# A change to a kernel

A Trainium2 kernel in raw Bass. Each change is traced through the code before it is run; then its result is given, and at the end why.

## The inputs

From the reference program:

~~~python
kernel_name = 'mk_prb_d1_jaxref_r4_2a484f'
_drawn_inputs = setup_inputs
def setup_inputs(seed: int=0):
    np.random.seed(seed)
    _w = jnp.asarray
    def _L0_attn_setup():
        import jax, jax.numpy as jnp
        import numpy as np
        N_HEADS = 16
        D_MODEL = 256
        SEQ_LEN = 512
        BATCH = 4
        key = jax.random.key(seed)
        k1, k2, k3 = jax.random.split(key, 3)
        std = 1.0 / np.sqrt(D_MODEL)
        x = jax.random.normal(k1, (BATCH, SEQ_LEN, D_MODEL), dtype=jnp.float32)
        w_qkv = std * jax.random.normal(k2, (D_MODEL, 3 * D_MODEL), dtype=jnp.float32)
        w_o = std * jax.random.normal(k3, (D_MODEL, D_MODEL), dtype=jnp.float32)
        return {'x': x, 'w_qkv': w_qkv, 'w_o': w_o}
    _L0_attn_in = _L0_attn_setup()
    def _L0_ffn_setup():
        import jax, jax.numpy as jnp
        import numpy as np
        B, T, C, E, K, CAP, H = (8, 512, 256, 8, 2, 1024, 1024)
        key = jax.random.key(seed)
        ks = jax.random.split(key, 6)
        s = 0.02
        return {'x': jax.random.normal(ks[0], (B, T, C), jnp.float32), 'rw1': s * jax.random.normal(ks[1], (C, H), jnp.float32), 'rb1': jnp.zeros((H,), jnp.float32), 'rw2': s * jax.random.normal(ks[2], (H, E), jnp.float32), 'rb2': jnp.zeros((E,), jnp.float32), 'ew1': s * jax.random.normal(ks[3], (E, C, H), jnp.float32), 'eb1': jnp.zeros((E, H), jnp.float32), 'ew2': s * jax.random.normal(ks[4], (E, H, C), jnp.float32), 'eb2': jnp.zeros((E, C), jnp.float32)}
    _L0_ffn_in = _L0_ffn_setup()
    _d = {'L0_attn_x': _L0_attn_in['x'], 'L0_attn_w_qkv': _L0_attn_in['w_qkv'], 'L0_attn_w_o': _L0_attn_in['w_o'], 'L0_ffn_rw1': _L0_ffn_in['rw1'], 'L0_ffn_rb1': _L0_ffn_in['rb1'], 'L0_ffn_rw2': _L0_ffn_in['rw2'], 'L0_ffn_rb2': _L0_ffn_in['rb2'], 'L0_ffn_ew1': _L0_ffn_in['ew1'], 'L0_ffn_eb1': _L0_ffn_in['eb1'], 'L0_ffn_ew2': _L0_ffn_in['ew2'], 'L0_ffn_eb2': _L0_ffn_in['eb2']}
    _x0 = _d['L0_attn_x']
    _d['L0_attn_x'] = jax.random.normal(jax.random.fold_in(jax.random.key(seed), 1), (8, 1024, 256), dtype=_x0.dtype)
    del _x0
    return _d
def setup_inputs(seed=0):
    import zlib
    import numpy as np
    out = dict(_drawn_inputs(seed))
    spreads = {'L0_ffn_rb1': (0.0, 0.1),
     'L0_ffn_rb2': (0.0, 0.1),
     'L0_ffn_eb1': (0.0, 0.423),
     'L0_ffn_eb2': (0.0, 0.1)}
    factors = {}
    for name, (base, spread) in spreads.items():
        noise = np.random.default_rng([zlib.crc32(name.encode()), seed]).standard_normal(out[name].shape)
        drawn = base * np.exp(spread * noise) if base else spread * noise
        out[name] = jnp.asarray(drawn.astype(out[name].dtype))
    for name, factor in factors.items():
        out[name] = (out[name] * factor).astype(out[name].dtype)
    return out
~~~

## The kernel

This version passes the check below. Parts that the changes do not touch are left out, as marked.

~~~python
from contextlib import ExitStack
import concourse.bass as bass
from concourse import mybir
F32 = mybir.dt.float32
F32R = mybir.dt.float32r
BF16 = mybir.dt.bfloat16
U32 = mybir.dt.uint32
I32 = mybir.dt.int32
ALU = mybir.AluOpType
ACT = mybir.ActivationFunctionType
AX = mybir.AxisListType.X
P = 128
BIG = 1.0e30
EPS = 1e-5
PARTS = 3
TERMS_Q = (0, 0, 0, 1, 1, 2)
TERMS_K = (0, 1, 2, 0, 1, 0)
def layer_kernel(nc, x, w_qkv, w_o, rw1, rb1, rw2, rb2, ew1, eb1, ew2, eb2, out):
    B, T, C = x.shape
    N = B * T
    H = rw1.shape[1]
    E = rw2.shape[1]
    CAP = 1024
    NH, DH = 16, 16
    KC = C // P
    MH = H // P
    BLK = 512
    TB = BLK // P
    HG = 4
    NG = NH // HG
    U = B * NG
    KT = T // P
    NT = len(TERMS_Q)
    KR = NT * DH
    ROW = 272
    TOKC, PVC = C, C + 4
    CH = 256
    assert (C, H, E, T, B) == (256, 1024, 8, 1024, 8) and N // BLK == 2 * B
    acc = nc.dram_tensor("acc", (N + P, C), F32).ap()
    disp = nc.dram_tensor("disp", (E * CAP, ROW), F32).ap()
    qkd = nc.dram_tensor("qk_parts", (B, 2, PARTS, 2, C, 512), BF16).ap()
    vhd = nc.dram_tensor("v_ones", (B, NG, P, KT, HG * 32), F32).ap()
    ctx = ExitStack()
    with ctx:
        def sb(name, shape, dt=F32, stack=ctx):
            return stack.enter_context(nc.sbuf_tensor(name, shape, dt))
        def sem(name):
            return ctx.enter_context(nc.semaphore(name))
# ... lines 49 to 52 left out
        before = sb("before", [P, P], BF16)
# ... lines 54 to 58 left out
        RB = 8 * MH
        phase = sem("phase")
        qs = [sb(f"qs{i}", [P, 2, HG, 512], BF16) for i in range(2)]
        ks = [sb(f"ks{i}", [P, 2, HG, 512], BF16) for i in range(4)]
        wstage = sb("wstage", [P, 2048])
        mxA = [sb(f"mxA{i}", [P, HG, 4]) for i in range(2)]
# ... lines 65 to 67 left out
        banks = [ctx.enter_context(nc.psum_tensor(f"bank{i}", [P, 512], F32)) for i in range(8)]
# ... lines 69 to 72 left out
        brow = sb("brow", [9 * MH, P], stack=p1)
        rw1h = sb("rw1h", [P, KC, H], F32R, p1)
        rw1l = sb("rw1l", [P, KC, H], F32R, p1)
        wqh = sb("wqh", [P, KC, 3 * C], F32R, p1)
        wql = sb("wql", [P, KC, 3 * C], F32R, p1)
        rw2p = sb("rw2p", [P, MH, 32], F32, p1)
        rb2b = sb("rb2b", [P, E], F32, p1)
        fill = sb("fill", [P, 8, ROW], F32, p1)
        xb = [sb(f"xb{i}", [P, TB, C], F32, p1) for i in range(2)]
        xn = [sb(f"xn{i}", [P, TB, ROW], F32, p1) for i in range(2)]
        xTh = [sb(f"xTh{i}", [P, KC, BLK], F32R, p1) for i in range(2)]
        xTl = [sb(f"xTl{i}", [P, KC, BLK], F32R, p1) for i in range(2)]
        hT = sb("hT", [P, MH, BLK], F32, p1)
        ltp = sb("ltp", [P, BLK], F32, p1)
        qst = [sb(f"qst{i}", [P, PARTS, BLK], BF16, p1) for i in range(4)]
        res = [sb(f"res{i}", [P, BLK], F32, p1) for i in range(4)]
        vst = sb("vst", [P, TB, NH, 32], F32, p1)
        stats = sb("stats", [P, TB, 6], F32, p1)
        mv = sb("mv", [P, TB, 2], F32, p1)
        veps = sb("veps", [P, TB], F32, p1)
        rstd = sb("rstd", [P, TB], F32, p1)
        minus_half = sb("minus_half", [P, TB], F32, p1)
        small = {n: sb(n, [P, TB, E], F32, p1) for n in
                 ("lg", "lg2", "eq", "oh0", "oh1", "cand", "pv0", "pv1", "iota8", "slotbase", "place", "over", "sel0", "sel1")}
        one = {n: sb(n, [P, TB], F32, p1) for n in
               ("top0", "top1", "f0", "f1", "gap", "egap", "den2", "w0", "w1", "tokf")}
        m8 = sb("m8", [P, TB, E], BF16, p1)
        msum = sb("msum", [P, E], F32, p1)
        carry = sb("carry", [P, E], BF16, p1)
        slotf = [sb(f"slotf{i}", [P, 2, TB], F32, p1) for i in range(2)]
        slots = [sb(f"slot{i}", [P, 2 * TB], U32, p1) for i in range(2)]
        p1.close()
        p2 = ctx
        qs += [sb(f"qs{i}", [P, 2, HG, 512], BF16, p2) for i in (2, 3)]
        vh = [sb(f"vh{i}", [P, KT, HG, 32], F32, p2) for i in range(2)]
        pt = [sb(f"pt{i}", [P, HG, 512], F32, p2) for i in range(2)]
        att = [sb(f"att{i}", [P, 512], F32, p2) for i in range(2)]
        attc = sb("attc", [P, KC, T], F32, p2)
        atth = sb("atth", [P, KC, T], F32R, p2)
        attl = sb("attl", [P, KC, T], F32R, p2)
        den = sb("den", [P, 512], F32, p2)
        rden = sb("rden", [P, 512], F32, p2)
        rsum = sb("rsum", [P, 16], F32, p2)
        nmr = sb("nmr", [16, P], F32, p2)
        mparts = [sb(f"mparts{i}", [16, PARTS, P], BF16, p2) for i in range(2)]
        w1h = sb("w1h", [P, 2048], F32R, p2)
        w1l = sb("w1l", [P, 2048], F32R, p2)
        w2h = sb("w2h", [P, 2048], F32R, p2)
        w2l = sb("w2l", [P, 2048], F32R, p2)
        ebias = sb("ebias", [P, MH], F32, p2)
        eb2b = sb("eb2b", [P, C], F32, p2)
        xd = [sb(f"xd{i}", [P, 2, ROW], F32, p2) for i in range(2)]
        dTh = sb("dTh", [P, KC, CH], F32R, p2)
        dTl = sb("dTl", [P, KC, CH], F32R, p2)
        hf = [sb(f"hf{i}", [P, 2, CH], F32, p2) for i in range(2)]
        hh = sb("hh", [P, MH, CH], F32R, p2)
        hl = sb("hl", [P, MH, CH], F32R, p2)
        eo = [sb(f"eo{i}", [P, C], F32, p2) for i in range(2)]
        wob = [sb(f"wob{i}", [P, 2, C], F32, p2) for i in range(2)]
        tok = [sb(f"tok{i}", [P, 2], U32, p2) for i in range(2)]
        wgt = [sb(f"wgt{i}", [P, 2], F32, p2) for i in range(2)]
        s_load = sem("small_loads")
        s_rw1 = sem("rw1_loaded")
        s_wq = sem("wqkv_loaded")
        s_accx = sem("acc_holds_x")
        s_fill = sem("disp_filled")
        c_pool = sem("constants_by_pool")
        sum4_step = sem("sum4_step")
        c_dve = sem("constants_by_dve")
        c_bias = sem("bias_transposed")
        x_ready = [sem(f"x_ready{i}") for i in range(2)]
        var_ready = sem("variance_ready")
        rstd_ready = sem("rstd_ready")
        ln_done = sem("ln_done")
        xT_ready = sem("xT_ready")
        hi_done = sem("hi_done")
        lo_done = sem("lo_done")
        g_ready = sem("g_ready")
        g_act = sem("g_act")
        g_dve = sem("g_dve")
        b1_done = sem("first_part_done")
        b2_done = sem("second_part_done")
        split_done = sem("parts_done")
        q_stored = [sem(f"q_stored{i}") for i in range(4)]
        v_stored = sem("v_stored")
        l_ready = sem("logit_parts_ready")
        lt_done = sem("logit_parts_read")
        s_ready = sem("logits_ready")
        m_ready = sem("choice_ready")
        p_ready = sem("places_ready")
        p_read = sem("places_read")
        gap_ready = sem("gap_ready")
        e_done = sem("gap_exp_done")
        slot_ready = sem("slot_ready")
        scat = [sem(f"scattered{i}") for i in range(2)]
        dstep = sem("dve_step")
        pool_passed, dve_passed, sp_passed = sem("pool_passed"), sem("dve_passed"), sem("sp_passed")
        qk_ready = [sem(f"qk_ready{i}") for i in range(4)]
        v_ready = [sem(f"v_ready{i}") for i in range(2)]
        s1_ready = sem("s1_ready")
        s1_max = sem("s1_max")
        mb_ready = sem("max_of_late_queries")
        mt_ready = sem("max_transposed")
        mn_ready = sem("max_negated")
        mp_step = sem("max_parts_step")
        mp_ready = sem("max_parts_ready")
        m_rows = [sem("max_rows_early"), sem("max_rows_late")]
        s2_ready = sem("s2_ready")
        exp_done = sem("exp_done")
        av_done = sem("av_done")
        den_ready = sem("den_ready")
        att_done = sem("att_done")
        att_moved = [sem(f"att_moved{i}") for i in range(2)]
        att_zero = sem("att_zeroed")
        att_hi = sem("att_hi")
        att_split = sem("att_split")
        f_ready = sem("f_ready")
        f_act = sem("f_act")
        f_dve = sem("f_dve")
        dhi_done = sem("dispatched_hi_done")
        tok_done = sem("token_rows_copied")
        h_hi = sem("h_hi_done")
        h_split = sem("h_split")
        w1_ld, w2_ld = sem("w1_loaded"), sem("w2_loaded")
        w1_hi, w2_hi = sem("w1_hi"), sem("w2_hi")
        w1_split, w2_split = sem("w1_split"), sem("w2_split")
        eb_ready = sem("expert_bias_ready")
        eb2_ld = sem("eb2_loaded")
        xd_ready = [sem(f"xd_ready{i}") for i in range(2)]
        eo_ready = sem("expert_rows_ready")
        added = sem("rows_added")
        s_out = sem("out_written")
        ringG = banks[0:4]
        bT = banks[4:6]
        bL, bR = banks[6], banks[7]
        GA, GD = 6, 8
        def g_end(g):
            if g < 8:
                return ("A", g // 2) if g % 2 == 0 else ("D", g // 2)
            return ("A", 4 + g - 8) if g < 10 else ("D", 4 + g - 10)
        def g_value(n, g):
            if g < 0:
                n, g = n - 1, g + 14
            who, k = g_end(g)
            return (g_act, (n + 2) * GA + k + 1) if who == "A" else (g_dve, (n + 2) * GD + k + 1)
        USES = []
        for g in range(NG):
# ... lines 220 to 224 left out
        FU = len(USES)
        FA = sum(e == "A" for _, _, e in USES)
        FD = FU - FA
        USE = {(g, k): n for n, (g, k, _) in enumerate(USES)}
        assert FU % 2 == 0
        def f_end(b, n):
            if n < 0:
                b, n = b - 1, n + FU
            who = USES[n][2]
            k = sum(USES[i][2] == who for i in range(n))
            return (f_act, (b + 1) * FA + k + 1) if who == "A" else (f_dve, (b + 1) * FD + k + 1)
        def f_full(b, g, k):
            return b * FU + USE[(g, k)] + 1
# ... lines 238 to 241 left out
        def f_bank(g, k):
            return ringF[USE[(g, k)] % 2]
        ADDS = [(g, k) for g, k, _ in USES if k[0] in "SW"]
        ADD = {gk: n for n, gk in enumerate(ADDS)}
        NA = len(ADDS)
        def add_done(b, n):
            return 16 + b * NA * 16 + 16 * (n + 1)
        STEP2 = [(0, k) for k in range(4)] + [(1, k) for k in range(8)]
        STEP1 = [(q, 0) for q in range(4)] + [(4, 0), (4, 1), (5, 0), (6, 0), (6, 1), (7, 0), (7, 1), (5, 1)]
        NS = 12
        APART = 1000
        BASE = {"T": (0, 1), "M1": (2, 2)}
        LONG = {**BASE, "H0": (4, 9), "H1": (10, 15), "H2": (16, 20), "M0": (21, 21), "H3": (22, 27)}
        SHORT = {**BASE, "H0": (4, 8), "H1": (9, 13), "H2": (14, 18), "M0": (19, 19), "H3": (20, 24)}
        SLOTS_G = [{**SHORT, "W0": (25, 28), "W1": (29, 32), "S0": (33, 40), "S1": (41, 47)},
# ... lines 257 to 259 left out
        WORK = {"T": 4, "M": 1, "H": 12, "S": 24, "W": 12}
        def slices(g, slot):
            got = []
            for k, (a, z) in SLOTS_G[g].items():
                if a <= slot <= z:
                    w, n = WORK[k[0]], z - a + 1
                    got.append((k, (slot - a) * w // n, (slot - a + 1) * w // n))
            return got
        def after(g, slot, kinds, lag):
            return [k for k, (a, z) in SLOTS_G[g].items() if k[0] in kinds and slot == z + lag]
        def att_value(b, gg, c):
            return 4 + 4 * b + {(0, 0): 2, (0, 1): 3, (1, 0): 4, (1, 1): 5}[gg, c]
        def next_blk(i, p):
            return (1, i) if p == 0 else (0, i + 1)
        block = ctx.enter_context(nc.Block())
        @block.sync
        def _(sp):
            for i in range(4):
                sp.sem_inc(q_stored[i], 16)
            sp.sem_inc(v_stored, 16)
            x_blk = x.rearrange("b (c t p) d -> (b c) p t d", t=TB, p=P)
            def load_x(blk, p):
                sp.dma_start(xb[p][:, :, :], x_blk[blk, :, :, :]).then_inc(x_ready[p], 16)
            load_x(0, 0)
            sp.dma_start(stage[:, :, :], rw1.rearrange("(k p) n -> p k n", p=P)).then_inc(s_rw1, 16)
            sp.dma_start(wqs[:, :, :], w_qkv.rearrange("(k p) n -> p k n", p=P)).then_inc(s_wq, 16)
            sp.dma_start(brow[0:8 * MH, :], eb1.rearrange("e (m p) -> (e m) p", p=P)).then_inc(s_load, 16)
            sp.dma_start(brow[8 * MH:9 * MH, :], rb1.rearrange("(m p) -> m p", p=P)).then_inc(s_load, 16)
            sp.dma_start(rb2b[:, :], rb2.rearrange("(a e) -> a e", a=1).to_broadcast([P, E])).then_inc(s_load, 16)
            sp.wait_ge(c_dve, 1)
            sp.dma_start(rw2p[:, :, 0:E], rw2.rearrange("(m p) e -> p m e", p=P)).then_inc(s_load, 16)
            sp.dma_start(wos[:, :, :], w_o.rearrange("(k p) n -> p k n", p=P)).then_inc(s_load, 16)
            for i in range(2):
                sp.wait_ge(scat[i], 16)
            sp.wait_ge(c_pool, 2)
            for a in range(E):
                sp.dma_start(disp[a * CAP:(a + 1) * CAP, :].rearrange("(n p) r -> p n r", p=P),
                             fill[:, :, :]).then_inc(s_fill, 16)
            with sp.Fori(0, B) as i:
                for p in range(2):
                    n = 2 * i + p
                    q, iq = next_blk(i, p)
                    sp.wait_ge(ln_done, n + 1)
                    load_x((n + 1) % (2 * B), q)
                    if p == 0:
                        sp.dma_start(acc[0:N, :].rearrange("(b t) d -> b t d", t=T)[i, :, :], x[i, :, :]
                                     ).then_inc(s_accx, 16)
                    s, v = g_value(n, 9)
                    sp.wait_ge(s, v)
                    for g in range(NG):
                        sp.dma_start(vhd[i, g, :, TB * p:TB * (p + 1), :],
                                     vst[:, :, HG * g:HG * (g + 1), :].rearrange("p t j e -> p t (j e)")
                                     ).then_inc(v_stored, 16)
                    for k in range(4):
                        sp.wait_ge(split_done, 4 + 4 * n + k + 1)
                        sp.dma_start(qkd[i, k // 2, :, p, P * (k % 2):P * (k % 2 + 1), :]
                                     .rearrange("a r t -> r a t"), qst[k][:, :, :]).then_inc(q_stored[k], 16)
            def load_stack(dst, which, terms, b, g, ready):
                for t, part in enumerate(terms):
                    sp.dma_start(dst[DH * t:DH * (t + 1), :, :, :].rearrange("r c j t -> r c (j t)"),
                                 qkd[b, which, part, :, HG * DH * g:HG * DH * (g + 1), :]
                                 .rearrange("c (d j) t -> d c (j t)", d=DH)).then_inc(ready, 16)
            def load_v(b, g, buf):
                sp.dma_start(vh[buf][:, :, :, :], vhd[b, g, :, :, :]).then_inc(v_ready[buf], 16)
            def load_disp(c, buf):
                sp.dma_start(xd[buf][:, :, :], disp.rearrange("(c s p) r -> c p s r", s=2, p=P)[c, :, :, :]
                             ).then_inc(xd_ready[buf], 16)
            def load_w1(e):
                sp.dma_start(wstage[:, :].rearrange("p (k n) -> p k n", k=KC),
                             ew1.rearrange("e (k p) n -> e p k n", p=P)[e, :, :, :]).then_inc(w1_ld, 16)
            def load_w2(e):
                sp.dma_start(wstage[:, :].rearrange("p (m n) -> p m n", m=MH),
                             ew2.rearrange("e (m p) n -> e p m n", p=P)[e, :, :, :]).then_inc(w2_ld, 16)
            for i in range(4):
                sp.wait_ge(q_stored[i], 16 + 16 * 2 * B)
            load_stack(ks[0], 1, TERMS_K, 0, 0, qk_ready[0])
            load_stack(qs[0], 0, TERMS_Q, 0, 0, qk_ready[0])
            load_w1(0)
            load_stack(ks[1], 1, TERMS_K, 0, 1, qk_ready[1])
            load_stack(qs[1], 0, TERMS_Q, 0, 1, qk_ready[1])
            sp.wait_ge(v_stored, 16 + 16 * 4 * 2 * B)
            sp.wait_ge(x_ready[0], 16 * (B + 1))
            sp.wait_ge(s_accx, 16 * B)
            for i in range(2):
                sp.wait_ge(scat[i], 16 + 128 * B)
            sp.sem_inc(phase, 1)
            sp.wait_ge(phase, 5)
            def store_max(u, h, g):
                sp.wait_ge(mp_ready, 1 + 2 * u + h + 1)
                for r in range(PARTS):
                    sp.dma_start(qs[g][KR + r:KR + r + 1, h, :, :]
                                 .rearrange("a j (t q) -> a (j t) q", q=P),
                                 mparts[h][:, r, :]).then_inc(m_rows[h], 16)
            def pack(b, g, c):
                u = NG * b + g
                sp.wait_ge(att_done, 2 + 2 * u + c + 1)
                sp.sem_inc(sp_passed, 1)
                sp.wait_ge(att_split, att_value(b - 1, g // 2, c))
                for j in range(HG):
                    row = DH * (HG * (g % 2) + j)
                    sp.dma_start(attc[row:row + DH, g // 2, 512 * c:512 * (c + 1)], att[c][32 * j:32 * j + DH, :]
                                 ).then_inc(att_moved[c], 16)
            load_v(0, 0, 0)
            load_disp(0, 0)
            store_max(0, 0, 0)
            sp.wait_ge(w1_split, 4)
            load_w2(0)
            with sp.Fori(0, B) as b:
                for g in range(NG):
                    u = NG * b + g
                    sp.wait_ge(av_done, 2 + NS * u)
                    load_v((b + (g + 1) // NG) % B, (g + 1) % NG, (g + 1) % 2)
                    g2 = (g + 2) % NG
                    b2 = (b + (g + 2) // NG) % B
                    load_stack(ks[g2], 1, TERMS_K, b2, g2, qk_ready[g2])
                    store_max(u, 1, g)
                    load_stack(qs[g2], 0, TERMS_Q, b2, g2, qk_ready[g2])
                    s, v = f_end(b, USE[(g - 1, "T")]) if g else f_end(b - 1, USE[(NG - 1, "T")])
                    sp.wait_ge(s, v)
                    load_disp((u + 1) % U, (g + 1) % 2)
                    if g == 0:
                        s, v = f_end(b - 1, USE[(NG - 1, "S1")])
                        sp.wait_ge(s, v)
                        sp.dma_start(eb2b[:, :], eb2[b, :].rearrange("(a n) -> a n", a=1).to_broadcast([P, C])
                                     ).then_inc(eb2_ld, 16)
                    if g == 1:
                        sp.wait_ge(w2_split, 4 * (b + 1))
                        load_w1((b + 1) % E)
                    pack(b, g, 0)
                    store_max(u + 1, 0, (g + 1) % NG)
                    if g == NG - 1:
                        sp.wait_ge(w1_split, 4 * (b + 2))
                        load_w2((b + 1) % E)
                    pack(b, g, 1)
            sp.wait_ge(added, 16 + 16 * (NA * B + 4))
            outf = out.rearrange("b t d -> (b t) d")
            for b in range(B):
                sp.dma_start(outf[T * b:T * (b + 1), :], acc[T * b:T * (b + 1), :]).then_inc(s_out, 16)
            sp.wait_ge(s_out, 16 * B)
            for i in range(4):
                sp.wait_ge(qk_ready[i], 192 * (B + (1 if i < 2 else 0)))
            sp.wait_ge(v_ready[0], 16 * (2 * B + 1))
            sp.wait_ge(xd_ready[0], 16 * (2 * B + 1))
            sp.wait_ge(w2_ld, 16 * (B + 1))
            sp.wait_ge(m_rows[0], 48 * (U + 2))
            for c in range(2):
                sp.wait_ge(att_moved[c], 64 * (U + 1))
        @block.gpsimd
        def _(pool):
            pool.sem_inc(split_done, 4)
            fi = fill[:, :, :].bitcast(I32)
            nc.gpsimd.memset(fill[:, :, :], 0.0).then_inc(c_pool, 1)
            pool.wait_ge(c_pool, 1)
            nc.gpsimd.iota(fi[:, :, TOKC:TOKC + 1], pattern=[[0, 8], [0, 1]], base=N, channel_multiplier=1
                           ).then_inc(c_pool, 1)
            nc.gpsimd.memset(ident[:, :], 0.0)
            nc.gpsimd.memset(identb[:, :], 0.0)
            nc.gpsimd.memset(mask_qk[:, :], 0.0)
            nc.gpsimd.memset(mask_kq[:, :], 0.0)
            nc.gpsimd.memset(before[:, :], 1.0)
            nc.gpsimd.memset(onesb[:, :], 1.0)
            nc.gpsimd.memset(sum4[:, :], 0.0)
            nc.gpsimd.memset(minus_half[:, :], -0.5)
            nc.gpsimd.iota(small["iota8"][:, :, :], pattern=[[0, TB], [1, E]], base=-E, channel_multiplier=0,
                           allow_small_or_imprecise_dtypes=True)
            nc.gpsimd.iota(small["slotbase"][:, :, :], pattern=[[0, TB], [CAP, E]], base=0, channel_multiplier=0,
                           allow_small_or_imprecise_dtypes=True)
            nc.gpsimd.iota(one["tokf"][:, :], pattern=[[P, TB]], base=0, channel_multiplier=1,
                           allow_small_or_imprecise_dtypes=True).then_inc(c_pool, 1)
            pool.wait_ge(c_pool, 3)
            for t in (ident, identb):
                nc.gpsimd.affine_select(out=t[:, :], in_=t[:, :], compare_op=ALU.not_equal, fill=1.0, base=0,
                                        pattern=[[-1, P]], channel_multiplier=1)
            nc.gpsimd.affine_select(out=mask_qk[:, :], in_=mask_qk[:, :], compare_op=ALU.is_ge, fill=-BIG, base=0,
                                    pattern=[[-1, P]], channel_multiplier=1)
            nc.gpsimd.affine_select(out=mask_kq[:, :], in_=mask_kq[:, :], compare_op=ALU.is_ge, fill=-BIG, base=0,
                                    pattern=[[1, P]], channel_multiplier=-1)
            nc.gpsimd.affine_select(out=before[:, :], in_=before[:, :], compare_op=ALU.is_gt, fill=0.0, base=0,
                                    pattern=[[1, P]], channel_multiplier=-1)
            for j in range(4):
                nc.gpsimd.affine_select(out=sum4[:, :], in_=sum4[:, :], compare_op=ALU.not_equal, fill=1.0,
                                        base=-32 * j, pattern=[[-1, E]], channel_multiplier=1).then_inc(sum4_step, 1)
                pool.wait_ge(sum4_step, j + 1)
            for i in range(4):
                o = nc.gpsimd.memset(ks[i][KR:KR + PARTS, :, :, :], 1.0)
            o.then_inc(sum4_step, 1)
            pool.wait_ge(sum4_step, 5)
            pool.sem_inc(c_pool, 1)
            pool.wait_ge(c_pool, 4)
            def inverse_deviation(n):
                pool.wait_ge(var_ready, n + 1)
                nc.gpsimd.tensor_tensor(rstd[:, :], veps[:, :], minus_half[:, :], ALU.pow).then_inc(rstd_ready, 1)
            for a, (lo, hi) in zip((scat[0], scat[1], added), ((0, 32), (32, 64), (64, 128))):
                pool.dma_start(acc[N + lo:N + hi, :], fill[lo:hi, 0, 0:C]).then_inc(a, 16)
            inverse_deviation(0)
            pool.wait_ge(s_fill, 16 * E)
            def settled():
                pool.sem_inc(pool_passed, 1)
            with pool.Fori(0, B) as i:
                for p in range(2):
                    n = 2 * i + p
                    inverse_deviation(n + 1)
                    for k in range(4):
                        pool.wait_ge(b2_done, 4 * n + k + 1)
                        nc.gpsimd.tensor_tensor(qst[k][:, 2, :], res[k][:, :], qst[k][:, 1, :],
                                                ALU.subtract).then_inc(split_done, 1)
                    pool.wait_ge(slot_ready, n + 1)
                    settled()
                    for k in range(2):
                        for t in range(TB):
                            nc.gpsimd.indirect_dma_start(
                                out=disp, out_offset=bass.IndirectOffsetOnAxis(
                                    ap=slots[p][:, TB * k + t:TB * k + t + 1], axis=0),
                                in_=xn[p][:, t, :], in_offset=None,
                                bounds_check=E * CAP - 1, oob_is_err=False).then_inc(scat[p], 16)
            for i in range(2):
                pool.wait_ge(scat[i], 16 + 128 * B)
            pool.wait_ge(added, 16)
            pool.drain().then_inc(phase, 1)
            pool.wait_ge(phase, 5)
            pool.sem_inc(mp_ready, 1)
            pool.sem_inc(h_split, 2)
            for h in range(2):
                pool.sem_inc(m_rows[h], 48)
            def low_w(e, i, hi_sem, done, wh, wl):
                pool.wait_ge(hi_sem, 4 * e + i + 1)
                q = slice(512 * i, 512 * (i + 1))
                nc.gpsimd.tensor_tensor(wl[:, q], wstage[:, q], wh[:, q].bitcast(F32), ALU.subtract).then_inc(done, 1)
            def low_att(b, gg, c):
                pool.wait_ge(att_hi, att_value(b, gg, c) - 4)
                q = slice(512 * c, 512 * (c + 1))
                nc.gpsimd.tensor_tensor(attl[:, gg, q], attc[:, gg, q], atth[:, gg, q].bitcast(F32), ALU.subtract
                                        ).then_inc(att_split, 1)
            def add_wo(b, r, prev):
                pool.wait_ge(added, prev)
                settled()
                pool.dma_start(acc[0:N, :].rearrange("(b k t p) c -> b k p t c", k=4, t=2, p=P)[b, r, :, :, :],
                               wob[r % 2][:, :, :], accum_op=ALU.add).then_inc(added, 16)
            def max_parts(u, h):
                M = 2 * u + h
                pool.wait_ge(m_rows[h], 48 * (u + 1))
                settled()
                nc.gpsimd.tensor_copy(mparts[h][:, 0, :], nm[:, :]).then_inc(mp_step, 1)
                pool.wait_ge(mp_step, 3 * M + 1)
                nc.gpsimd.tensor_tensor(nmr[:, :], nm[:, :], mparts[h][:, 0, :], ALU.subtract).then_inc(mp_step, 1)
                pool.wait_ge(mp_step, 3 * M + 2)
                settled()
                nc.gpsimd.tensor_copy(mparts[h][:, 1, :], nmr[:, :]).then_inc(mp_step, 1)
                pool.wait_ge(mp_step, 3 * M + 3)
                nc.gpsimd.tensor_tensor(mparts[h][:, 2, :], nmr[:, :], mparts[h][:, 1, :], ALU.subtract
                                        ).then_inc(mp_ready, 1)
            def part(b, g, k):
                u = NG * b + g
                if k[0] == "M":
                    s, v = f_end(b, USE[(g, k)])
                    pool.wait_ge(s, v)
                    if k == "M1":
                        max_parts(u, 1)
                    else:
                        max_parts(u + 1, 0)
                if k[0] == "H":
                    r = int(k[1])
                    pool.wait_ge(h_hi, 4 * u + r + 1)
                    nc.gpsimd.tensor_tensor(hl[:, 2 * r:2 * r + 2, :], hf[r % 2][:, :, :],
# ... lines 524 to 579 left out
        def _(act):
            act.sem_inc(g_act, 2 * GA)
            def high(k, n, q):
                act.wait_ge(xT_ready, n + 1)
                nc.scalar.activation(xTh[q][:, k, :], bT[k][:, :], ACT.Copy).then_inc(hi_done, 1)
# ... lines 585 to 588 left out
            with act.Fori(0, B) as i:
                for p in range(2):
                    n = 2 * i + p
                    q, iq = next_blk(i, p)
                    for m in range(0, 8, 2):
                        act.wait_ge(g_ready, 14 * n + m + 1)
                        nc.scalar.activation(hT[:, m, :], ringG[(14 * p + m) % 4][:, :], ACT.Relu,
                                             bias=biasT[:, RB + m:RB + m + 1]).then_inc(g_act, 1)
                    act.wait_ge(v_stored, 16 + 64 * n)
                    for k in range(2):
                        act.wait_ge(g_ready, 14 * n + 8 + k + 1)
                        nc.scalar.activation(vst[:, 2 * k:2 * k + 2, :, 0:DH],
                                             ringG[(14 * p + 8 + k) % 4][:, :].rearrange("p (t h d) -> p t h d", t=2, d=DH),
                                             ACT.Copy).then_inc(g_act, 1)
                    def second(k):
                        s, v = g_value(n, 10 + k)
                        act.wait_ge(s, v)
                        nc.scalar.activation(qst[k][:, 1, :], res[k][:, :], ACT.Copy).then_inc(b2_done, 1)
# ... lines 607 to 624 left out
            RS = 1.0 / float(C) ** 0.5
            def exps(u, s, j):
                c, kt = STEP2[s]
                nq = 512 * (c + 1) - max(P * kt, 512 * c)
                if j == 0:
                    act.wait_ge(av_done, NS * u + s + 1)
                act.wait_ge(s2_ready, 48 * u + 4 * s + j + 1)
                nc.scalar.activation(pt[s % 2][:, j, 0:nq], bS2[j % 2][:, 0:nq], ACT.Exp, scale=RS
                                     ).then_inc(exp_done, 1)
# ... lines 634 to 654 left out
            def high_att(b, gg, c, moved):
                act.wait_ge(att_moved[c], moved)
                q = slice(512 * c, 512 * (c + 1))
                nc.scalar.activation(atth[:, gg, q], attc[:, gg, q], ACT.Copy).then_inc(att_hi, 1)
            def high_h(b, g, k):
                r = int(k[1])
                s, v = f_end(b, USE[(g, k)])
                act.wait_ge(s, v)
                nc.scalar.activation(hh[:, 2 * r:2 * r + 2, :], hf[r % 2][:, :, :], ACT.Copy).then_inc(h_hi, 1)
            def high_w(e, i, ld, hi_sem, wh):
                act.wait_ge(ld, 16 * (e + 1))
                nc.scalar.activation(wh[:, 512 * i:512 * (i + 1)], wstage[:, 512 * i:512 * (i + 1)], ACT.Copy
                                     ).then_inc(hi_sem, 1)
# ... lines 668 to 697 left out
        def _(dve):
            chain = {"base": 0, "n": 0}
            def link(ins):
                chain["n"] += 1
                ins.then_inc(dstep, 1)
                dve.wait_ge(dstep, chain["base"] + chain["n"])
            dve.sem_inc(g_dve, 2 * GD)
            dve.sem_inc(ln_done, 1)
            dve.sem_inc(lt_done, 1)
# ... lines 707 to 732 left out
            def low(k, n, q):
                dve.wait_ge(hi_done, 2 * n + k + 1)
                nc.vector.tensor_tensor(xTl[q][:, k, :], bT[k][:, :], xTh[q][:, k, :].bitcast(F32), ALU.subtract
                                        ).then_inc(lo_done, 1)
            layer_norm(0, 0, 0)
            dve.wait_ge(c_bias, 1)
# ... lines 739 to 765 left out
            def bc(ap):
                return ap.rearrange("p (t a) -> p t a", a=1).to_broadcast([P, TB, E])
            with dve.Fori(0, B) as i:
                S_ = small
                chain["base"] = start + i * CHAIN1
                chain["n"] = 0
                for p in range(2):
                    n = 2 * i + p
                    q, iq = next_blk(i, p)
                    for m in range(1, 8, 2):
                        dve.wait_ge(g_ready, 14 * n + m + 1)
                        nc.vector.tensor_scalar(hT[:, m, :], ringG[(14 * p + m) % 4][:, :],
                                                biasT[:, RB + m:RB + m + 1], 0.0, ALU.add, ALU.max).then_inc(g_dve, 1)
                    layer_norm(n + 1, q, iq)
                    dve.wait_ge(l_ready, n + 1)
                    nc.vector.tensor_copy(ltp[:, :], bL[:, :]).then_inc(lt_done, 1)
                    def rest(k):
                        dve.wait_ge(b1_done, 4 * n + k + 1)
                        dve.wait_ge(split_done, 4 * n + k + 1)
                        nc.vector.tensor_tensor(res[k][:, :], ringG[(14 * p + 10 + k) % 4][:, :],
                                                qst[k][:, 0, :], ALU.subtract).then_inc(g_dve, 1)
                    rest(0)
                    rest(1)
# ... lines 789 to 844 left out
            def reduce(u, s, j, par):
                qt, kc = STEP1[s]
                nk = 512 if kc < qt // 4 else P * (qt % 4 + 1)
                dve.wait_ge(s1_ready, 48 * u + 4 * s + j + 1)
                dst = mxA[par][:, j, qt:qt + 1] if qt < 4 else mxB[par][:, j, qt - 4, kc:kc + 1]
                nc.vector.tensor_reduce(dst, bS1[j % 2][:, 0:nk], AX, ALU.max).then_inc(s1_max, 1)
            def late_max(u, par):
                dve.wait_ge(s1_max, APART + 2 + 48 * (u + 1))
                nc.vector.tensor_reduce(mxBr[:, :], mxB[par][:, :, :, :].rearrange("p j t k -> p (j t) k"), AX, ALU.max
                                        ).then_inc(mb_ready, 1)
            def attend(u, g, c, stage):
                D = 3 * (2 * u + c)
# ... lines 857 to 874 left out
            def part(b, g, k):
# ... lines 876 to 884 left out
                if k[0] == "M":
                    M = 2 * u + (1 if k == "M1" else 2)
# ... lines 887 to 930 left out
        def _(pe):
            mm = nc.tensor.matmul
            def pass3(dst, ah, al, bh, bl, t, first, last):
                a, b = ((ah, bh), (ah, bl), (al, bh))[t]
                return mm(dst, a, b, start=(first and t == 0), stop=(last and t == 2))
            def mm3(dst, ah, al, bh, bl, first, last):
                mm(dst, ah, bh, start=first, stop=False)
                mm(dst, ah, bl, start=False, stop=False)
                return mm(dst, al, bh, start=False, stop=last)
# ... lines 940 to 944 left out
            def transposes(n, q):
                pe.wait_ge(ln_done, n + 2)
                for k in range(KC):
                    for t in range(TB):
                        o = nc.tensor.transpose(bT[k][:, P * t:P * (t + 1)], xn[q][:, t, P * k:P * (k + 1)], ident[:, :])
                o.then_inc(xT_ready, 1)
            transposes(0, 0)
            pe.wait_ge(c_dve, 4)
            with pe.Fori(0, B) as i:
                for p in range(2):
# ... lines 955 to 957 left out
                    def free(g):
                        s, v = g_value(n, g - 4)
                        pe.wait_ge(s, v)
                        return ringG[(14 * p + g) % 4]
                    pe.wait_ge(lo_done, 2 * n + 2)
                    for m in range(MH):
                        dst = free(m)
# ... lines 965 to 985 left out
                    def qk_tile(k):
                        dst = free(10 + k)
                        for c in range(KC):
                            o = mm3(dst[:, :], wqh[:, c, P * k:P * (k + 1)], wql[:, c, P * k:P * (k + 1)],
                                    xh[:, c, :], xl[:, c, :], c == 0, c == KC - 1)
                        o.then_inc(g_ready, 1)
# ... lines 992 to 1012 left out
            def s1_chunk(u, s, j, g):
                qt, kc = STEP1[s]
                diag = kc == qt // 4
                nk = P * (qt % 4 + 1) if diag else 512
                pe.wait_ge(s1_max, APART + 48 * u + 4 * s + j + 1)
                bank = bS1[j % 2]
                o = mm(bank[:, 0:nk], qs[g][0:KR, qt // 4, j, P * (qt % 4):P * (qt % 4 + 1)], ks[g][0:KR, kc, j, 0:nk],
                       start=True, stop=True)
                if diag:
                    o = mm(bank[:, nk - P:nk], identb[:, :], mask_qk[:, :], start=False, stop=True, skip_group_check=True)
                o.then_inc(s1_ready, 1)
            def s2_chunk(u, s, j, g):
# ... lines 1025 to 1029 left out
                bank = bS2[j % 2]
                o = mm(bank[:, 0:nq], ks[g][0:KR + PARTS, kt // 4, j, P * (kt % 4):P * (kt % 4 + 1)],
                       qs[g][0:KR + PARTS, c, j, q0 - 512 * c:512],
                       start=True, stop=True)
                if diag:
                    o = mm(bank[:, 0:P], identb[:, :], mask_kq[:, :], start=False, stop=True, skip_group_check=True)
                o.then_inc(s2_ready, 1)
            def av_step(u, s, g):
                c, kt = STEP2[s]
                q0 = max(P * kt, 512 * c)
                nq = 512 * (c + 1) - q0
                pe.wait_ge(exp_done, 2 + 48 * u + 4 * s + 4)
                if kt == 0:
                    pe.wait_ge(att_done, 2 * u + c + 1)
                for j in range(HG):
                    o = mm(bAV[c][32 * j:32 * j + 32, q0 - 512 * c:512], vh[g % 2][:, kt, j, :], pt[s % 2][:, j, 0:nq],
                           start=(kt == 0), stop=True, tile_position=(0, 32 * j), skip_group_check=True)
                o.then_inc(av_done, 1)
            def wo_pass(dst, r, i):
                t, gg, n = i // 6, i // 3 % 2, i % 3
                ts = slice(P * (2 * r + t), P * (2 * r + t + 1))
                return pass3(dst[:, C * t:C * (t + 1)], atth[:, gg, ts], attl[:, gg, ts], woh[:, gg, :], wol[:, gg, :],
                             n, gg == 0, gg == KC - 1)
            def part(b, g, k, lo, hi):
                u = NG * b + g
                n = USE[(g, k)]
                dst = f_bank(g, k)
                r = int(k[1]) if len(k) > 1 else 0
                if lo == 0:
                    if k == "T":
                        pe.wait_ge(xd_ready[g % 2], 16 * (2 * b + g // 2 + 1))
                    if k == "M0":
                        pe.wait_ge(s1_max, APART + 2 + 48 * (u + 1) + 16)
                    if k == "M1":
                        pe.wait_ge(mb_ready, u + 1)
                    if k == "H0":
                        if g == 0:
                            pe.wait_ge(w1_split, 4 * (b + 1))
                        s, v = f_end(b, USE[(g, "T")])
                        pe.wait_ge(s, v)
                    if k == "S0" and g == 0:
                        pe.wait_ge(w2_split, 4 * (b + 1))
                    if k in ("W0", "W2"):
                        pe.wait_ge(att_split, att_value(b - 1, 1, r // 2))
                    s, v = f_end(b, n - 2)
                    pe.wait_ge(s, v)
                for i in range(lo, hi):
                    if k == "T":
                        c, st = i // 2, i % 2
                        o = nc.tensor.transpose(dst[:, CH * c + P * st:CH * c + P * (st + 1)],
                                                xd[g % 2][:, st, P * c:P * (c + 1)], ident[:, :])
                    elif k == "M0":
                        o = nc.tensor.transpose(dst[0:16, 0:P], mxA[(g + 1) % 2][:, :, :].rearrange("p j t -> p (j t)"),
                                                ident[:, :])
                    elif k == "M1":
                        o = nc.tensor.transpose(dst[0:16, 0:P], mxBr[:, :], ident[:, :])
                    elif k[0] == "H":
                        h, c, t = i // 6, i // 3 % 2, i % 3
                        m = 2 * r + h
                        w = slice(H * c + P * m, H * c + P * (m + 1))
                        o = pass3(dst[:, CH * h:CH * (h + 1)], w1h[:, w], w1l[:, w], dTh[:, c, :], dTl[:, c, :],
                                  t, c == 0, c == KC - 1)
                    elif k[0] == "S":
                        m, t = i // 3, i % 3
                        if k == "S0" and i % 6 == 0:
                            pe.wait_ge(h_split, 2 + 4 * u + m // 2 + 1)
                        ss = slice(P * r, P * (r + 1))
                        w = slice(C * m, C * (m + 1))
                        o = pass3(dst[:, 0:C], hh[:, m, ss], hl[:, m, ss], w2h[:, w], w2l[:, w], t, m == 0, m == MH - 1)
                    else:
                        o = wo_pass(dst, r, i)
                if hi == WORK[k[0]]:
                    o.then_inc(f_ready, 1)
            pe.wait_ge(g_act, (2 * B + 2) * GA - GA)
            pe.wait_ge(g_dve, (2 * B + 2) * GD - GD)
            pe.wait_ge(qk_ready[0], 192)
            for s in range(NS):
                for j in range(HG):
                    s1_chunk(0, s, j, 0)
                if s == 5:
                    pe.wait_ge(s1_max, APART + 2 + 16)
                    nc.tensor.transpose(bAV[1][0:16, 0:P], mxA[0][:, :, :].rearrange("p j t -> p (j t)"), ident[:, :]
                                        ).then_inc(mt_ready, 1)
            pe.wait_ge(phase, 5)
            with pe.Fori(0, B) as b:
                for g in range(NG):
                    u = NG * b + g
                    g1 = (g + 1) % NG
                    pe.wait_ge(qk_ready[g1], 192 * (b + 1 + (g + 1) // NG))
                    pe.wait_ge(v_ready[g % 2], 16 * (2 * b + g // 2 + 1))
                    pe.wait_ge(m_rows[0], 48 * (u + 2))
                    for slot in range(NS * HG):
                        s, j = slot // HG, slot % HG
                        if slot == 4 * HG:
                            pe.wait_ge(m_rows[1], 48 * (u + 2))
                        s2_chunk(u, s, j, g)
                        s1_chunk(u + 1, s, j, g1)
                        if j == 1 and s > 0:
                            av_step(u, s - 1, g)
                        for k, lo, hi in slices(g, slot):
                            part(b, g, k, lo, hi)
                    if g == NG - 1:
                        part(b, g, "S1", 0, 6)
                    av_step(u, NS - 1, g)
                    if g == NG - 1:
                        part(b, g, "S1", 6, WORK["S"])
            pe.wait_ge(att_split, att_value(B - 1, 1, 1))
            for r in range(4):
                s, v = f_end(B - 1, FU - 2 + r) if r < 2 else (f_act, (B + 1) * FA + r - 1)
                pe.wait_ge(s, v)
                for i in range(WORK["W"]):
                    o = wo_pass(ringF[r % 2], r, i)
                o.then_inc(f_ready, 1)
CHAIN1 = 48
_INS = ['L0_attn_x', 'L0_attn_w_qkv', 'L0_attn_w_o', 'L0_ffn_rw1', 'L0_ffn_rb1', 'L0_ffn_rw2', 'L0_ffn_rb2',
        'L0_ffn_ew1', 'L0_ffn_eb1', 'L0_ffn_ew2', 'L0_ffn_eb2']
_OUTS = [((8, 1024, 256), 'float32')]
def kernel(**inputs):
    import numpy as _np
    import concourse.bacc as _bacc
    from concourse import mybir as _mybir
    from concourse.bass_utils import run_bass_kernel_spmd as _run
    nc = _bacc.Bacc("TRN2", target_bir_lowering=False, num_devices=1)
    arrays, args = {}, []
    for name in _INS:
        a = _np.ascontiguousarray(inputs[name])
        arrays[f"in_{name}_dram"] = a
        args.append(nc.dram_tensor(f"in_{name}_dram", a.shape, _mybir.dt.from_np(a.dtype), kind="ExternalInput").ap())
    for i, (shape, dtype) in enumerate(_OUTS):
        dt = _mybir.dt.from_np(_np.dtype(dtype))
        args.append(nc.dram_tensor(f"out_{i}_dram", shape, dt, kind="ExternalOutput").ap())
    layer_kernel(nc, *args)
    r = _run(nc, [arrays], core_ids=[0])
    got = tuple(r.results[0][f"out_{i}_dram"] for i in range(len(_OUTS)))
    return got[0]
~~~

## The check

Each version is built for the chip and then run in the instruction-level simulator with its race detector on. The run must end, and the outputs must be finite and agree with the reference within bounds. A version can fail by a data race, a semaphore race, a deadlock, NaN or inf, wrong values, a read of memory that it has not written, or a refusal by the build. The simulator fills memory that was never written with NaN and refuses most reads of bytes that still belong to an earlier tile. The race detector takes semaphore waits and drains, with what follows from them, as order. Queue order serves between TensorE's matmuls and transposes, except in the row-tile case below; on another engine it does not order a compute instruction's write after an earlier compute instruction's read, whatever the distance. It also counts as data races, when nothing orders them, two engines on one PSUM bank and 32-partition quadrant, reads included; two matmuls from different row tiles of one tiling mode into one bank and quadrant; and two Pool instructions in which different Q7 cores both read or both write the same 16 partitions, the cores being counted from each operand's start partition. A wait on an engine's compute instruction covers its earlier compute instructions. Most reads of SBUF or PSUM bytes last written under another tensor's name are refused, padding included.

## Change 1, to the kernel above

~~~diff
--- before.py
+++ after.py
@@ -138,6 +138,7 @@
         s_fill = sem("disp_filled")
         c_pool = sem("constants_by_pool")
         sum4_step = sem("sum4_step")
+        k_ones = sem("ones_rows_of_k")
         c_dve = sem("constants_by_dve")
         c_bias = sem("bias_transposed")
         x_ready = [sem(f"x_ready{i}") for i in range(2)]
@@ -332,6 +333,7 @@
                              ew2.rearrange("e (m p) n -> e p m n", p=P)[e, :, :, :]).then_inc(w2_ld, 16)
             for i in range(4):
                 sp.wait_ge(q_stored[i], 16 + 16 * 2 * B)
+            sp.wait_ge(k_ones, 1)
             load_stack(ks[0], 1, TERMS_K, 0, 0, qk_ready[0])
             load_stack(qs[0], 0, TERMS_Q, 0, 0, qk_ready[0])
             load_w1(0)
@@ -440,10 +442,6 @@
                 nc.gpsimd.affine_select(out=sum4[:, :], in_=sum4[:, :], compare_op=ALU.not_equal, fill=1.0,
                                         base=-32 * j, pattern=[[-1, E]], channel_multiplier=1).then_inc(sum4_step, 1)
                 pool.wait_ge(sum4_step, j + 1)
-            for i in range(4):
-                o = nc.gpsimd.memset(ks[i][KR:KR + PARTS, :, :, :], 1.0)
-            o.then_inc(sum4_step, 1)
-            pool.wait_ge(sum4_step, 5)
             pool.sem_inc(c_pool, 1)
             pool.wait_ge(c_pool, 4)
             def inverse_deviation(n):
@@ -452,6 +450,9 @@
             for a, (lo, hi) in zip((scat[0], scat[1], added), ((0, 32), (32, 64), (64, 128))):
                 pool.dma_start(acc[N + lo:N + hi, :], fill[lo:hi, 0, 0:C]).then_inc(a, 16)
             inverse_deviation(0)
+            for i in range(4):
+                o = nc.gpsimd.memset(ks[i][:, :, :, :], 1.0)
+            o.then_inc(k_ones, 1)
             pool.wait_ge(s_fill, 16 * E)
             def settled():
                 pool.sem_inc(pool_passed, 1)
@@ -1100,8 +1101,9 @@
                         o = wo_pass(dst, r, i)
                 if hi == WORK[k[0]]:
                     o.then_inc(f_ready, 1)
-            pe.wait_ge(g_act, (2 * B + 2) * GA - GA)
-            pe.wait_ge(g_dve, (2 * B + 2) * GD - GD)
+            pe.wait_ge(g_act, (2 * B + 2) * GA)
+            pe.wait_ge(g_dve, (2 * B + 2) * GD)
+            pe.wait_ge(lo_done, 2 * (2 * B + 1))
             pe.wait_ge(qk_ready[0], 192)
             for s in range(NS):
                 for j in range(HG):
~~~

### Trace

1. The hunks, in order.
 - New semaphore `k_ones`.
 - SP gets `sp.wait_ge(k_ones, 1)` before the first `load_stack(ks[0], ...)`.
 - Pool loses the four memsets of `ks[i][KR:KR + PARTS]`, their increment of `sum4_step` and the wait for 5.
 - Pool gets, after `inverse_deviation(0)`, four memsets of the whole `ks[i][:, :, :, :]`, the last one incrementing `k_ones`.
 - PE's waits after the first phase rise from `(2 * B + 2) * GA - GA` and its GD twin to the full products, and `pe.wait_ge(lo_done, 2 * (2 * B + 1))` is added.

2. `k_ones` counts. It has one increment, on the memset of `ks[3]`, outside any Fori, and one wait for 1 on SP. One increment can meet that wait, and nothing clears it. Pool instructions are not a barrier between Q7 cores, so does the increment cover `ks[0]` to `ks[2]`? The check counts a wait on an engine's compute instruction as covering its earlier compute instructions, and the Trainium skill's GPSIMD page says completion needs all eight cores. All four memsets are therefore behind SP's wait.

3. The widened memset against the loads. `KR = 6 * 16 = 96`; `load_stack` writes rows 0..95, in six pieces of 16. The old memset wrote only 96..98, so write-after-write on rows 0..95 is new. The first writers are SP's loads of `ks[0]` and `ks[1]`, then `load_stack(ks[g2], ...)` in the loop with g2 = 2, 3, 0, 1. All stand after SP's wait in SP's own program. Could a load start early? The wait is on the issuing sequencer, so no DMA is issued before it. Loads do not overwrite the ones; rows 99..127 are never read.

4. Who writes rows 96..98 before the first read? `s1_chunk` reads `[0:KR]`, while `s2_chunk` reads `ks[g][0:KR + PARTS, ...]`. For g = 0: memset, `k_ones`, SP, load, `qk_ready[0]`, PE. For g = 2: the load in SP's loop increments `qk_ready[2]`, and PE waits for 192 on it before unit 2. The ones are written under the name ks, and qs rows 96..98 still come from `store_max`. This read stays covered.

5. Could another name share those bytes while the memset runs late, during the first phase? `ks` goes on `ctx` before the p1 tensors and is not closed by `p1.close()`, so later allocations do not reuse it. The definitions of `stage`, `wqs` and `wos` are left out. No printed line ties them to ks.

6. Legality and cores. The memset is bf16 SBUF on Pool, `[128, 2, 4, 512]`, starting at partition 0. No other printed Pool instruction touches ks, so two cores meeting on one group of 16 partitions does not arise here.

7. What left with the removed wait? `pool.wait_ge(sum4_step, 5)` also stood before `pool.sem_inc(c_pool, 1)`. The loop over j still ends with `pool.wait_ge(sum4_step, 4)` on the last affine_select, covering ident, identb, masks, `before` and the plain memsets. c_pool still reaches 4 after those constants. A printed wait for 5 on `sum4_step` remains nowhere.

8. Can SP's wait lock? Pool reaches the memsets after `inverse_deviation(0)`, which needs `var_ready` 1 from the first layer norm. SP has issued `load_x(0, 0)` long before. SP's `s_fill` DMAs need scat at 16 and c_pool at 2, all ahead of the memsets. No cycle appears.

9. PE's raised counts, B = 8. g_act: 12 from `act.sem_inc(g_act, 2 * GA)`, 6 per trip over 16 trips: 108 = 18 * 6. g_dve: 16 + 8 * 16 = 144 = 18 * 8. Both are exactly reached. At n = 15, `rest(3)` needs b1_done and the preset split_done; Act's second parts need g_dve; Pool's third needs b2_done. None needs PE work after the loop.

10. Is lo_done 34 reachable? `low` adds one for each of two k per block, so 34 means 17 blocks, 0 to 16. Its calls are left out. Printed evidence for block 16: `layer_norm(n + 1, q, iq)` with no exception at n = 15, `inverse_deviation(n + 1)` likewise, SP's `load_x((n + 1) % (2 * B), q)`, and Act's computed `q, iq` in its loop. PE's wait `2 * n + 2` already requires block n's two before trip n, so the lookahead starts with block 0 outside the loop. The total 2 + 32 = 34 agrees, though the call lines themselves are unseen. A lower total would hang here.

11. The raised waits only add order to the early `s1_chunk` and the transpose into `bAV[1]`; none of the old ordering is removed.

12. Weighing: no fault follows from a printed line. The riskiest new access is the full-row memset against the ks loads, closed by `sp.wait_ge(k_ones, 1)`. The remaining doubt is the unseen `low` calls behind 34. The forecast is a pass.

Verdict before the run: it passes the check (chance of passing: 88 in 100).

### Result

The version passed the check.

## Why change 1 passed

A near version failed with a data race:

~~~text
RaceCondition: Serialization hazard (Pool instruction with Q7 core 6 writing SBUF partitions 96-111 then Pool instruction with Q7 core 0 writing SBUF partitions 96-111): the earlier instruction is Pool instruction #31 and engine Pool is only synchronized with Pool instructions through #27 when the current instruction issues; two Q7 cores both reading, or both writing, the same 16 SBUF partitions at the same time can corrupt data and hang the Pool engine (seen on trn2 hardware). Make the Pool engine wait for the earlier instruction's completion before it issues the current one.
Earlier instruction:
[cut]
~~~

From that version to this one:

~~~diff
--- before.py
+++ after.py
@@ -334,4 +334,5 @@
             for i in range(4):
                 sp.wait_ge(q_stored[i], 16 + 16 * 2 * B)
+            sp.wait_ge(k_ones, 1)
             load_stack(ks[0], 1, TERMS_K, 0, 0, qk_ready[0])
             load_stack(qs[0], 0, TERMS_Q, 0, 0, qk_ready[0])
@@ -451,5 +452,5 @@
             inverse_deviation(0)
             for i in range(4):
-                o = nc.gpsimd.memset(ks[i][KR:KR + PARTS, :, :, :], 1.0)
+                o = nc.gpsimd.memset(ks[i][:, :, :, :], 1.0)
             o.then_inc(k_ones, 1)
             pool.wait_ge(s_fill, 16 * E)
@@ -1112,5 +1113,4 @@
                     nc.tensor.transpose(bAV[1][0:16, 0:P], mxA[0][:, :, :].rearrange("p j t -> p (j t)"), ident[:, :]
                                         ).then_inc(mt_ready, 1)
-            pe.wait_ge(k_ones, 1)
             pe.wait_ge(phase, 5)
             with pe.Fori(0, B) as b:
~~~

The riskiest place is the four memsets queued right after `inverse_deviation(0)` with no Pool wait between. The check's rule, repeated in the message, forbids two Pool instructions in which different Q7 cores write the same 16 SBUF partitions unless a wait or an explicit drain separates them. It counts partitions, not tensors, and cores from each operand's start partition.

The near version wrote `ks[i][KR:KR + PARTS, :, :, :]`. With `KR` = 96, core 0 serves partitions 96 to 98. The earlier instruction, #31, had core 6 on 96-111, so its operand starts at 0. It is likely the `pow` that writes `rstd[:, :]`; the message's cut leaves that unnamed. Pool was synchronized only through #27.

`ks[i][:, :, :, :]` starts at partition 0, so core 6 serves 96-111 in both instructions and the overlap of cores is gone. In the original kernel, `pool.wait_ge(sum4_step, j + 1)` ahead of the memsets and `pool.wait_ge(sum4_step, 5)` behind them kept the offset write apart.

The wider memset also writes rows 0 to 95, which `load_stack` fills. `sp.wait_ge(k_ones, 1)` puts it ahead of those loads, and `qk_ready` carries the order to PE. The wide memset without that SP wait was not run.

On a chip. No chip run of this version is shown, and a pass in the simulator leaves that open.

The trace in hindsight. Step 6 holds the deciding fact, the memset "starting at partition 0", but closes for a wrong reason. It says "No other printed Pool instruction touches ks, so two cores meeting on one group of 16 partitions does not arise here." Sharing a tensor is not needed: the `pow` writes `rstd`, and the near version raced over partitions 96-111. Equal start partitions are what close it.

Step 12 therefore named the ks loads as the riskiest access and missed the core assignment; its line, `sp.wait_ge(k_ones, 1)`, does close that separate risk.

Steps 3, 4 and 9 recount correctly: rows 0..95, 192 per pair of loads, 108 and 144. Step 10 rested on left-out calls of `low`; the pass settles that 34 is reached. Step 8 rested on the left-out `layer_norm`; the pass shows no deadlock there.

To carry over. When a Pool memset moves away from its waits, compare its start partition with those of the unsynchronized Pool instructions around it: an operand written from partition 96 and one written from 0 that reaches partition 96 put different Q7 cores on the same 16 partitions, even in different tensors.
